# A change to a kernel

A Trainium2 kernel in raw Bass for eight cores. Each change is traced through the code before it is run; then its result is given, and at the end why.

## The inputs

From the reference program:

~~~python
kernel_name = 'mk_conv_preact_d2_conv_nchw256_r2_b7f186'
~~~

The reference program's inputs, by name, type and shape, before any split over the cores:

~~~text
x: float32 [16, 128, 56, 56]
L0_conv_ke_w: float32 [128, 16, 3, 3]
L0_conv_ke_g: float32 [128]
L0_conv_ke_b: float32 [128]
L0_conv_em1_w: float32 [64, 128, 1, 1]
L0_conv_em1_g: float32 [64]
L0_conv_em1_b: float32 [64]
L0_conv_em2_w: float32 [144, 32, 1, 1]
L0_conv_em2_bias: float32 [144]
L0_conv_gn_g: float32 [144]
L0_conv_gn_b: float32 [144]
L0_conv_c1_w: float32 [128, 64, 1, 1]
L0_conv_c1_g: float32 [128]
L0_conv_c1_b: float32 [128]
L0_conv_bn_g: float32 [128]
L0_conv_bn_b: float32 [128]
L0_conv_se1_w: float32 [64, 128, 1, 1]
L0_conv_se1_bias: float32 [64]
L0_conv_se_g: float32 [64]
L0_conv_se_b: float32 [64]
L0_conv_se2_w: float32 [256, 64, 1, 1]
L0_conv_se2_bias: float32 [256]
L1_conv_offset_w: float32 [18, 128, 3, 3]
L1_conv_offset_b: float32 [18]
L1_conv_deform_w: float32 [128, 128, 3, 3]
L1_conv_gn_gamma: float32 [128]
L1_conv_gn_beta: float32 [128]
~~~

## The kernel

This version passes the check below. Parts that the changes do not touch are left out, as marked.

~~~python
from contextlib import ExitStack
import numpy as np
import concourse.bass as bass
from concourse import mybir
from concourse.alu_op_type import AluOpType as ALU
ACT = mybir.ActivationFunctionType
F32 = mybir.dt.float32
F32R = mybir.dt.float32r
BF16 = mybir.dt.bfloat16
I32 = mybir.dt.int32
C = 128
CORES = 8
IMAGES = 2
HW = 56
PIX = HW * HW
PADW = HW + 2
TAPS = 9
ROWS = 8
CHUNKS = HW // ROWS
CPX = ROWS * HW
EPS = 1e-5
BN_SCALE = float(np.float32(1.0) / np.sqrt(np.float32(1.0 + EPS)))
HID = 64
SP = 8
KGROUPS = C // SP
REACH = 2
WIN = 11
TSTEP = WIN - 2 * (REACH + 1)
TILES = (HW - WIN) // TSTEP + 1
EDGE = WIN - REACH - 1
# ... lines 31 to 38 stand in the diff
CROWS = 5
OFFK = 3 * REP + CROWS
HAT_TAPS = 5
HAT_GROUPS = -(-TAPS // HAT_TAPS)
HAT_ONE = HAT_TAPS * WIN
HAT_LOW = 64
HAT_ROWS = HAT_LOW + HAT_ONE
OFF_ROUNDS = ((0, 1, 2, 3), (4, 5, 6))
QUARTER = 32
# ... lines 48 to 54 left out
SLOW_SRC = SLOW_ROWS * HW
# ... lines 56 to 80 left out
    at = tuple(range(n)) if last else SAMPLES_AT
    return [at.index(t)] if t in at else []
SAMPLES_AT = (0, 1, 3, 4, 6, 7)
BANDS = IMAGES * TILES
# ... lines 85 to 90 left out
HATS_AT = (2, 5)
# ... lines 92 to 95 left out
def new_chunks(order):
    need, seen = [], set()
    for s in range(TILES):
        rows = range(START[order[s]], START[order[s]] + SIZE[order[s]])
# ... lines 100 to 103 left out
NEW_CHUNKS = [new_chunks(order) for order in ORDERS]
def ring_uses():
# ... lines 106 to 111 left out
    for s in range(1, BANDS + 1):
        per = 1 if s < BANDS else 2
        for t in range(TAPS):
# ... lines 115 to 117 left out
            if s == BANDS and t in LAST_AT:
                k = LAST_AT.index(t)
                share(s, t, s - 1, 0, range(k * LAST_TAPS, (k + 1) * LAST_TAPS))
        uses[s][TAPS] += [("sample", s - 1, k) for k in pieces_at(band_of(s - 1), TAPS, s == BANDS)]
    share(BANDS, TAPS, BANDS - 1, 1, range(TAPS))
    return uses, work
def hats_at(g, t):
# ... lines 125 to 134 stand in the diff
TAP_ORDER = (0, 5, 6, 7, 8, 1, 2, 3, 4)
PAIR_FIRST, PAIR_SECOND = (1, 3), (2, 4)
PAIR_ADDED = (3, 5)
ADDS = TAPS - 1 - len(PAIR_FIRST)
# ... lines 139 to 153 left out
def work_order():
# ... lines 155 to 171 left out
    for s in range(CHUNKS + 2):
        conv, mixed = s < CHUNKS, 1 <= s <= CHUNKS
# ... lines 174 to 258 left out
ORDER_PLACE = {stage: i for i, stage in enumerate(ORDER_OF_WORK)}
SMALLS = ("x_mean", "w_mean", "rows", "hidden", "logits", "x1_mean", "d_mean", "far")
SMALL = {stage: i for i, stage in enumerate(stage for stage in ORDER_OF_WORK if stage[0] in SMALLS)}
ROOTS = ("x_scale", "w_scale", "x1_scale", "d_scale")
ROOT = {stage: i for i, stage in enumerate(stage for stage in ORDER_OF_WORK if stage[0] in ROOTS)}
# ... lines 264 to 270 stand in the diff
            if latest.get(b) is not None and latest[b] not in before:
                before.append(latest[b])
            latest[b] = use
            taken[b] = len(places)
        places[use] = banks, before
# ... lines 276 to 285 left out
    for stage, *at in ORDER_OF_WORK:
# ... lines 287 to 296 left out
        elif stage == "tap":
            n, c, p = at
            u = c * TAPS + p
            if n == 0:
                take(("tap", n, u), (1, 2, 5)[u % 3])
            else:
                take(("tap", n, u), u % 4 if step is None else side(step))
        elif stage == "off" and at[2] == 0:
            take(("off", *at[:2]), 4 + at[1] if at[0] == 0 else 7)
# ... lines 306 to 313 stand in the diff
            for i, p, taps in CONV_WORK[step][t]:
                if taps[0] == 0:
                    held.add(ring(("conv", i, p)))
                if taps[-1] == TAPS - 1:
                    b = places["conv", i, p][0][0]
# ... lines 319 to 323 left out
BANKS = bank_uses()
class Steps:
    def __init__(self, sem, per):
        self.sem, self.per = sem, per
    def value(self, image, k):
        return image * self.per + k
def build(nc, dram):
    x_d, out_d = dram["x"], dram["out"]
    ctx = ExitStack()
    with ctx:
        def sb(name, shape, dt=F32, scope=ctx):
            return scope.enter_context(nc.sbuf_tensor(name, shape, dt))
        def sem(name, per=0):
            s = ctx.enter_context(nc.semaphore(name))
            return Steps(s, per)
# ... lines 339 to 348 left out
        last_tap = slice(0, KGROUPS)
        inv_hi = sb("inv_hi", [C, TAPS, C], F32R)
        inv_lo = sb("inv_lo", [C, TAPS, C], F32R)
        off_w = sb("off_w", [C, TAPS, REP])
        def_w = sb("def_w", [C, TAPS, C])
        se1_w = sb("se1_w_sb", [C, HID])
# ... lines 355 to 362 stand in the diff
        idle = sb("idle", [C, 4])
        x_0 = sb("x_0", [C, PIX])
        x_1 = sb("x_1", [C, PIX])
        k_im = sb("k_im", [C, PIX])
# ... lines 367 to 391 left out
        far = sb("far", [C, IMAGES * rounds + 2])
# ... lines 393 to 396 left out
        with ExitStack() as early:
            stage = [sb(f"stage_{i}", [STAGED, QUARTERS, n * PADW], scope=early) for i, n in enumerate(staged_rows)]
            vp_0 = sb("vp_0", [C, PADW, PADW], scope=early)
            h_0 = sb("h_0", [C, PIX], F32R, scope=early)
# ... lines 401 to 407 stand in the diff
        xp_of = xp_0, xp
        vp_of = vp_0, vp
        h_of = h_0, h_im
        k_of = d_im, k_im
# ... lines 412 to 415 left out
        R_of = R_0, y_im[:, :].bitcast(BF16)[0:OFFK, 0:PIX]
# ... lines 417 to 432 left out
        pair = [ctx.enter_context(nc.psum_tensor(f"pair{i}", [C, 2, 512], F32)) for i in range(4)]
        bank = [pair[i // 2][:, i % 2, :] for i in range(8)]
# ... lines 435 to 492 left out
        off_mid = sem("off_mid", rounds)
        off_ready = sem("off_ready", rounds)
        off_moved = [sem(f"off_moved_{c}", 16 * 3) for c in range(CHUNKS)]
# ... lines 496 to 507 stand in the diff
        win_read = sem("win_read")
        slot_mm = sem("slot_mm")
        slot_read = sem("slot_read")
# ... lines 511 to 539 left out
        PROD_SLOTS = CHUNKS - len(PAIR_ADDED)
# ... lines 541 to 549 left out
        def s_of(g):
            return field_of(g)[0:SRC]
        def s_tap(q):
            return s_of(q // TAPS)[:, q % TAPS].rearrange("p r w -> p (r w)")
        def group(k):
            return range(WIN_TILES * k, min(WIN_TILES * (k + 1), TILES))
        def across(tiles):
            return slice(START[tiles[0]], START[tiles[-1]] + SIZE[tiles[-1]])
        def part_of(i, p):
            tiles = PARTS[i][p]
# ... lines 560 to 566 stand in the diff
                 (gn3[:], "gn3"), (gsel[:], "gsel"), (ident[:], "ident"), (ones[:], "ones"),
                 (se1_w[:], "se1_w"), (se2_w[:], "se2_w"), (off_w[:], "off_w"), (def_w[:], "def_w"),
                 (far_w[:], "far_w"), (slow_bias[:], "slow_bias")]
        EARLY_LOADS = 11
# ... lines 571 to 577 left out
        def of(n, i):
            first = n % IMAGES * 4 + i
# ... lines 580 to 590 left out
        def offsets_split(engine, ops, n, i, parts, rests):
            rows = len(OFF_ROUNDS[i]) * REP
# ... lines 593 to 596 left out
            ops.tensor_tensor(third, rest, second, ALU.subtract).then_inc(off_ready.sem, 1)
        block = ctx.enter_context(nc.Block())
        @block.sync
        def _(sp):
            def load_x(n):
                for i, (lo, hi) in enumerate(((0, HALF * CPX), (HALF * CPX, PIX))):
                    sp.dma_start(x_of[n][:, lo:hi], x_d[n][:, lo:hi]).then_inc(x_in[n][i].sem, 16)
            def stage_image(n):
                for g, (cs, b) in enumerate(zip(KE_GROUPS[n], KE_BUFFER[n])):
                    if g < 2:
                        sp.wait_ge(xp_ready.sem, xp_ready.value(n, g + 1))
                    if g >= 2:
                        sp.wait_ge(ke_mm.sem, ke_mm.value(n, KE_GROUPS[n][g - 2][-1] + 1))
                    elif n > 0:
                        before = max(i for i, used in enumerate(KE_BUFFER[n - 1]) if used == b)
                        sp.wait_ge(ke_mm.sem, ke_mm.value(n - 1, KE_GROUPS[n - 1][before][-1] + 1))
                    size = (len(cs) * ROWS + 2) * PADW - 2
                    for i in range(QUARTERS):
                        rows = xp_of[n][i * QUARTER:(i + 1) * QUARTER].rearrange("p h w -> p (h w)")
# ... lines 616 to 619 left out
            def load_coords(n):
                sp.wait_ge(r_cleared.sem, n + 1)
                sp.dma_start(R_of[n][3 * REP:OFFK, :], dram["coords"]).then_inc(coords_in.sem, 16)
            def move_offsets(n, parts, R):
                for i, cs in enumerate(OFF_ROUNDS):
                    sp.wait_ge(off_ready.sem, off_ready.value(n, i + 1))
                    for j, c in enumerate(cs):
# ... lines 627 to 632 stand in the diff
                    sp.wait_ge(y2_ready.sem, y2_ready.value(n, end))
                    sp.dma_start(out_d[index][:, at * CPX:end * CPX], d[:, at * CPX:end * CPX]).then_inc(out_stored.sem, 16)
                    at = end
            sp.dma_start(pair_avg[:], dram["pair_avg"]).then_inc(pair_in.sem, 16)
            load_x(0)
# ... lines 638 to 644 stand in the diff
                sp.dma_start(tile, dram[name]).then_inc(late_in.sem, 16)
# ... lines 646 to 651 stand in the diff
            sp.wait_ge(out_stored.sem, stored)
            sp.wait_ge(flag_set.sem, 1)
            with sp.If(sp.value_load(flag_i[0:1, 0:1], min_val=0, max_val=C) > 0):
                sp.dma_start(slow_sel, dram["slow_sel"]).then_inc(slow_in.sem, 16)
                for m in range(IMAGES):
                    move_offsets(IMAGES + m, parts_of[0], R_of[0])
                    store_out(IMAGES + m, d_im, m, (FINISH,))
                sp.wait_ge(out_stored.sem, stored + 16 * IMAGES)
        @block.gpsimd
        def _(pool):
            pool.memset(half_neg[:], -0.5).then_inc(pool_set.sem, 1)
            for im in PADDED:
                for edge in (0, PADW - 1):
                    pool.memset(im[:, edge, :], 0.0).then_inc(pool_set.sem, 1)
# ... lines 666 to 672 stand in the diff
                pool.tensor_tensor(rstd[:, of(n, kind)], var[:, of(n, kind)], half_neg[:], ALU.pow
                                   ).then_inc(gn_rstd.sem, 1)
            def take_wait(i):
# ... lines 676 to 685 left out
            def windows(g, k):
# ... lines 687 to 694 left out
                for j in range(len(group(k))):
                    last = pool.tensor_copy(
                        win[:, w % 2, j * SRC:(j + 1) * SRC].rearrange("p (r w) -> p r w", w=WIN),
                        xp1_of[d][:, y:y + WIN, x + TSTEP * j:x + TSTEP * j + WIN])
                last.then_inc(win_copied.sem, 1)
            def clear_offsets(n):
                pool.wait_ge(x1_moments_ready.sem, n + 1)
                pool.memset(R_of[n][0:3 * REP, :], 0.0).then_inc(r_cleared.sem, 1)
# ... lines 703 to 731 left out
            with pool.If(pool.value_load(flag_i[0:1, 0:1], min_val=0, max_val=C) > 0):
                for m in range(IMAGES):
                    root(m, slow_root(m), GN_X1)
                    pool.wait_ge(xp1_ready.sem, xp1_ready.value(IMAGES + m + 1, 0))
                    for k in range(SLOW_GROUPS):
# ... lines 737 to 740 left out
                        pool.tensor_copy(rows3(win[:, k % 2, 0:WIN_TILES * SLOW_SRC]),
                                         xp1[:, y:y + SLOW_ROWS * WIN_TILES, 1:1 + HW]).then_inc(slow_copied.sem, 1)
# ... lines 743 to 748 left out
        def _(act):
# ... lines 750 to 763 left out
            def k_relu(n, c):
# ... lines 765 to 770 left out
                nc.scalar.activation(chunk(k_of[n], c), bank[BANKS["ke", n, c][0][0]][:, 0:CPX], ACT.Relu, scale=bns[:, 0:1],
                                     bias=vec("ke_b"), accum_out=sums[:, 0, n, c:c + 1]).then_inc(k_ready.sem, 1)
            def v_scale(n, c):
                act.wait_ge(c1_mm.sem, c1_mm.value(n, c + 1))
                nc.scalar.activation(shifted(vp_of[n], 4, c), rows3(bank[BANKS["c1", n, c][0][0]][:, 0:CPX]), ACT.Identity,
                                     scale=bns[:, 1:2], bias=vec("c1_b")).then_inc(v_ready.sem, 1)
            def h_relu(n, c):
# ... lines 778 to 783 left out
                nc.scalar.activation(h_full[:, u % 2, :], z[HID:C], ACT.Relu, scale=bns[HID:C, 2:3],
                                     bias=vec("em1_b")[HID:C]).then_inc(h_read.sem, 1)
            def y_relu(n, c):
                act.wait_ge(added.sem, added.value(n, (c + 1) * ADDS))
                nc.scalar.activation(chunk(y_of[n], c), chunk(y_of[n], c), ACT.Relu, scale=bns[:, 3:4],
                                     bias=vec("bn_b"), accum_out=sums[:, 1, n, c:c + 1]).then_inc(y_ready.sem, 1)
            def y_scale(n, i):
                if i == 0:
                    act.wait_ge(att_chain.sem, att_chain.value(n + 1, 0))
                nc.scalar.activation(chunk(y_of[n], i), chunk(y_of[n], i), ACT.Copy, scale=att[:, 0:1]).then_inc(y_scaled.sem, 1)
            def offsets_first(n, i, place, parts):
                rows = len(OFF_ROUNDS[i]) * REP
                act.wait_ge(off_mm.sem, off_mm.value(n, i + 1))
                nc.scalar.activation(parts[0:rows, 0, i, :], place[0:rows, 0:CPX], ACT.Identity,
                                     bias=vec("offset_b", rows)).then_inc(off_hi.sem, 1)
            def read_sample(i, k):
# ... lines 800 to 802 left out
                act.wait_ge(slot_mm.sem, SLOT["sample", i, k] + 1)
                src = bank[BANKS["sample", i, k][0][0]][:, 0:nt * n]
                to = field_of(i)[:, t0:t0 + nt, :, across(tiles)]
                if len(tiles) == 1:
                    to = to.rearrange("p t r w -> p (t r) w")
                    src = src.rearrange("p (q w) -> p q w", w=SIZE[tiles[0]])
                else:
                    to = to.rearrange("p t r (j w) -> p j (t r) w", j=len(tiles))
                    src = src.rearrange("p (j q w) -> p j q w", j=len(tiles), w=SIZE[tiles[0]])
                nc.scalar.activation(to, src, ACT.Copy, scale=-1.0).then_inc(slot_read.sem, 1)
            def read_conv(i, p):
                b = band_of(i)
                cols, n = part_of(i, p)
                act.wait_ge(slot_mm.sem, SLOT["conv", i, p] + 1)
# ... lines 817 to 842 stand in the diff
                act.wait_ge(logit_ready.sem, n + 1)
                nc.scalar.activation(att[:, 4:6], att[:, 2:4], ACT.Exp).then_inc(exp_ready.sem, 1)
            def finish(n, i, d):
                act.wait_ge(d_scale.sem, n + 1)
                nc.scalar.activation(chunk(d, i), chunk(d, i), ACT.Relu, scale=shift[:, of(n, 2)], bias=shift[:, of(n, 3)]
# ... lines 848 to 872 left out
            with act.If(act.value_load(flag_i[0:1, 0:1], min_val=0, max_val=C) > 0):
                act.wait_ge(late_in.sem, N_LATE)
                for m in range(IMAGES):
# ... lines 876 to 878 left out
                    for c in range(CHUNKS):
                        for t in range(TAPS):
# ... lines 881 to 885 left out
                            nc.scalar.activation(slow_x[0:SLOW_SRC], slow_x[0:SLOW_SRC], ACT.Relu, scale=-1.0,
                                                 bias=1.0).then_inc(slow_hx.sem, 1)
                            for u in range(SLOW_CHUNKS):
                                if u >= 2:
                                    act.wait_ge(slow_s.sem, r * SLOW_CHUNKS + u - 1)
                                nc.scalar.activation(slow_y[0:SLOW_SRC, u % 2, :], bank[1][0:SLOW_SRC, 0:CPX], ACT.Abs,
                                                     bias=slow_bias[:, u:u + 1]).then_inc(slow_ay.sem, 1)
# ... lines 893 to 896 left out
                        nc.scalar.activation(chunk(d_im, c), bank[5][:, 0:CPX], ACT.Copy).then_inc(slow_dv.sem, 1)
# ... lines 898 to 901 left out
        def _(dve):
            def prepare():
                nc.vector.memset(far[:], 0.0).then_inc(vecs_set.sem, 1)
# ... lines 905 to 909 left out
                nc.vector.tensor_tensor(em2_lo[:], em2_w[:], em2_hi[:], ALU.subtract).then_inc(vecs_set.sem, 1)
# ... lines 911 to 983 left out
            def weights(n, part):
# ... lines 985 to 996 left out
                nc.vector.tensor_tensor(inv_lo[:, taps, :], w_full, inv_hi[:, taps, :], ALU.subtract).then_inc(w_ready.sem, 1)
            def tap(n, c, p):
# ... lines 999 to 1004 left out
                elif p in PAIR_SECOND:
                    if c:
                        dve.wait_ge(pair_ready.sem, pair_ready.value(n, (c - 1) * len(PAIR_ADDED) + PAIR_SECOND.index(p) + 1))
# ... lines 1008 to 1016 left out
                if p in PAIR_ADDED:
# ... lines 1018 to 1020 left out
                    nc.vector.tensor_tensor(first, first, prod(n, PROD_SLOTS + j), ALU.add).then_inc(pair_ready.sem, 1)
# ... lines 1022 to 1052 left out
            def x1_sum(n, i):
# ... lines 1054 to 1059 left out
                if i >= 2:
                    c = i - 2
                    dve.wait_ge(x1_ready.sem, x1_ready.value(n, c + 1))
                    last = nc.vector.bn_stats(st[:, c, :], chunk(x, c))
# ... lines 1064 to 1078 left out
            def offsets_rest(n, i, place, parts, rests):
                rows = len(OFF_ROUNDS[i]) * REP
                dve.wait_ge(off_hi.sem, off_hi.value(n, i + 1))
                nc.vector.scalar_tensor_tensor(rests[0:rows, i, :], place[0:rows, 0:CPX], vec("offset_b", rows), parts[0:rows, 0, i, :],
                                               ALU.add, ALU.subtract).then_inc(off_rest.sem, 1)
            def offsets_reach(n, i, parts):
                rows = len(OFF_ROUNDS[i]) * REP
# ... lines 1086 to 1088 left out
            def far_most():
                n = IMAGES * rounds
                dve.wait_ge(far_part.sem, n)
                chain(far_chain, 0)(nc.vector.tensor_reduce(far[:, n:n + 1], far[:, 0:n], AX, ALU.max))
                nc.vector.tensor_scalar(far[:, n + 1:n + 2], far[:, n:n + 1], float(REACH), None, ALU.is_ge
                                        ).then_inc(far_ready.sem, 1)
            def far_flag():
                i = SMALL["far",]
                dve.wait_ge(small_mm.sem, i + 1)
# ... lines 1098 to 1113 stand in the diff
                tiles = group(k)
                place = bank[BANKS["sources", w][0][0]]
                dve.wait_ge(win_mm.sem, w + 1)
                if g:
                    dve.wait_ge(slot_mm.sem, SLOT["sample", g - 1, last_piece(band_of(g - 1), tiles[-1])] + 1)
                nc.vector.tensor_copy(gT[:, tiles[0]:tiles[-1] + 1, :], place[0:SRC, 0:len(tiles) * C].rearrange(
                    "p (j c) -> p j c", c=C)).then_inc(win_read.sem, 1)
            def band_stats(g):
                d, s = divmod(g, TILES)
                b = band_of(g)
                dve.wait_ge(slot_read.sem, SLOT["conv", g, len(PARTS[g]) - 1] + 1)
# ... lines 1125 to 1139 stand in the diff
                    band_stats(g - 3)
                if g == BANDS and t == TAPS:
                    band_stats(g - 2)
                    band_stats(g - 1)
            def d_moments(n):
                dve.wait_ge(d_stats.sem, (n + 1) * TILES)
                moments(chain(d_chain, n), std[:], MV_D, d_moments_ready)
            def d_norm(n, i, j):
# ... lines 1148 to 1153 left out
                nc.vector.tensor_tensor(shift[:, of(n, 3)], vec("gn_beta"), tmp, ALU.subtract).then_inc(d_scale.sem, 1)
# ... lines 1155 to 1184 left out
            with dve.If(dve.value_load(flag_i[0:1, 0:1], min_val=0, max_val=C) > 0):
                for m in range(IMAGES):
                    dve.wait_ge(out_stored.sem, 16 * (sum(len(ends) for ends in OUT_PARTS) + m))
                    for c in range(CHUNKS):
                        got = nc.vector.bn_stats(st[:, c, :], chunk(x_of[m], c))
# ... lines 1190 to 1199 left out
                    for c in range(CHUNKS):
# ... lines 1201 to 1214 left out
                        nc.vector.bn_stats(std[:, c, :], bank[5][:, 0:CPX]).then_inc(slow_stats.sem, 1)
# ... lines 1216 to 1219 left out
        def _(pe):
            mm = nc.tensor.matmul
            def bank_free(*use):
                for kind, *at in BANKS[use][1]:
                    if kind in SMALLS:
                        pe.wait_ge(small_read.sem, SMALL[(kind, *at)] + 1)
# ... lines 1226 to 1231 left out
                    elif kind == "em2":
                        pe.wait_ge(em2_read.sem, em2_read.value(at[0], at[1] + 1))
                    elif kind == "tap":
                        pe.wait_ge(prod_ready.sem, prod_ready.value(at[0], at[1] + 1))
                    elif kind == "off":
                        pe.wait_ge(off_rest.sem, off_rest.value(at[0], at[1] + 1))
# ... lines 1238 to 1244 stand in the diff
                        pe.wait_ge(slot_read.sem, SLOT[(kind, *at)] + 1)
            def keep_clock(times, chunks=0):
                if chunks:
# ... lines 1248 to 1250 left out
            def group_mean(kind, ready, image):
                pe.wait_ge(ready.sem, image + 1)
                mm(small[:, 0:3], pair_avg[:], mv[:, kind, :], start=True, stop=True).then_inc(small_mm.sem, 1)
            def kernel_mean(n):
                pe.wait_ge(w_moments_ready.sem, n + 1)
                mm(small[:, 0:3], gsel[:], mvw[:], start=True, stop=False)
                mm(small[:, 0:3], gsel[last_tap], mvw2, start=False, stop=True).then_inc(small_mm.sem, 1)
            def kernel_rows(n, part):
                pe.wait_ge(diag_ready.sem, diag_ready.value(n, part + 1))
                mm(small[:, 0:3 * C], ones[:], diag[:, 3 * part:3 * part + 3, :].rearrange("p t c -> p (t c)"), start=True, stop=True
                   ).then_inc(small_mm.sem, 1)
            def ke(n, c, row):
# ... lines 1263 to 1269 left out
                for i in range(QUARTERS):
                    seen = stage[KE_BUFFER[n][g]][:, i, :].rearrange("p (h w) -> p h w", w=PADW)[:, top:top + ROWS, 0:HW]
                    last = mm(place[i * QUARTER:(i + 1) * QUARTER, 0:CPX], ke_w[:, i, row, :], seen,
                              start=row == 0, stop=row == COLS - 1)
                if row == COLS - 1:
                    last.then_inc(ke_mm.sem, 1)
# ... lines 1276 to 1280 left out
            def em1(n, c):
# ... lines 1282 to 1285 left out
                mm(o, em1_w[:, 1, :], chunk(k_of[n], c), start=False, stop=True).then_inc(em1_mm.sem, 1)
            def em2(n, c):
                bank_free("em2", n, c)
                pe.wait_ge(h_ready.sem, h_ready.value(n, c + 1))
                first, second = BANKS["em2", n, c][0]
                for o, cols in ((bank[first][:, 0:CPX], slice(0, C)), (bank[second][last_tap, 0:CPX], slice(C, None))):
                    mm(o, em2_hi[:, cols], chunk(h_of[n], c), start=True, stop=False)
                    last = mm(o, em2_lo[:, cols], chunk(h_of[n], c), start=False, stop=True)
                last.then_inc(em2_mm.sem, 1)
            def tap(n, c, p):
# ... lines 1296 to 1302 left out
                mm(place, inv_lo[:, TAP_ORDER[p], :], chunk(h_of[n], c), start=False, stop=True).then_inc(we_mm.sem, 1)
            def attention_hidden(n):
                pe.wait_ge(gap_ready.sem, n + 1)
                mm(small[0:HID, 0:1], se1_w[:], gap[:, 2:3], start=True, stop=True).then_inc(small_mm.sem, 1)
            def attention_logits(n):
                pe.wait_ge(t_ready.sem, n + 1)
                mm(small[:, 0:1], se2_w[:, 0, :], se_t[:, 1:2], start=True, stop=True)
                mm(small[:, 1:2], se2_w[:, 1, :], se_t[:, 1:2], start=True, stop=True).then_inc(small_mm.sem, 1)
            def offsets(n, i, t, x, place):
                if i == 0 and t == 0:
                    pe.wait_ge(xp1_ready.sem, xp1_ready.value(n + 1, 0))
                for j, c in enumerate(OFF_ROUNDS[i]):
                    last = mm(place[j * REP:(j + 1) * REP, 0:CPX], off_w[:, t, :], shifted(x, t, c),
                              start=t == 0, stop=t == TAPS - 1)
                if t == TAPS - 1:
                    last.then_inc(off_mm.sem, 1)
# ... lines 1319 to 1322 left out
            def samples(i, k):
# ... lines 1324 to 1328 left out
                for u, j in enumerate(tiles):
                    last = mm(bank[BANKS["sample", i, k][0][0]][:, u * n:(u + 1) * n], gT[:, j, :],
                              s_of(i)[:, t0:t0 + nt, :, across((j,))], start=True, stop=True)
                last.then_inc(slot_mm.sem, 1)
            def convolution(i, p, taps):
# ... lines 1334 to 1338 left out
                for t in taps:
                    last = mm(bank[BANKS["conv", i, p][0][0]][:, 0:n], def_w[:, t, :], field_of(i)[:, t, :, cols],
                              start=t == 0, stop=t == TAPS - 1)
                if taps[-1] == TAPS - 1:
                    last.then_inc(slot_mm.sem, 1)
            def transposes(g, k):
# ... lines 1345 to 1348 left out
                for j in range(len(group(k))):
                    last = nc.tensor.transpose(place[0:SRC, C * j:C * (j + 1)], win[:, w % 2, SRC * j:SRC * (j + 1)],
                                               ident[:])
                last.then_inc(win_mm.sem, 1)
            def distances(g, a):
# ... lines 1354 to 1378 stand in the diff
                if g and t == 0:
                    pe.wait_ge(p_ready.sem, g * TAPS)
                for kind, i, k in RING[g][t]:
                    if kind == "sample":
# ... lines 1383 to 1412 left out
            with pe.If(pe.value_load(flag_i[0:1, 0:1], min_val=0, max_val=C) > 0):
                pe.wait_ge(p_ready.sem, BANDS * TAPS)
                pe.wait_ge(slot_read.sem, len(SLOT))
                pe.wait_ge(win_read.sem, BANDS * WIN_GROUPS)
                pe.wait_ge(slow_in.sem, 16)
                for m in range(IMAGES):
# ... lines 1419 to 1423 left out
                    for k in range(SLOW_GROUPS):
# ... lines 1425 to 1427 left out
                        for u in range(WIN_TILES):
                            last = nc.tensor.transpose(bank[6][0:SLOW_SRC, C * u:C * (u + 1)],
                                                       win[:, k % 2, SLOW_SRC * u:SLOW_SRC * (u + 1)], ident[:])
                        last.then_inc(slow_win.sem, 1)
                    for c in range(CHUNKS):
                        for t in range(TAPS):
# ... lines 1434 to 1440 left out
                            last.then_inc(slow_bc.sem, 1)
# ... lines 1442 to 1448 left out
                        last.then_inc(slow_conv.sem, 1)
# ... lines 1450 to 1453 left out
def layouts(a):
# ... lines 1455 to 1462 left out
        first = g * per % QUARTER
# ... lines 1464 to 1488 left out
    given = {"offset_b": ob, "em2_bias_a": kb[:C], "em2_bias_b": kb[C:], "se2_bias0": a["se2_bias"][0::2],
             "se2_bias1": a["se2_bias"][1::2], "em1_g": np.tile(a["em1_g"], 2), "em1_b": np.tile(a["em1_b"], 2)}
# ... lines 1491 to 1498 left out
def constants():
# ... lines 1500 to 1512 left out
    def selection(rows, sy, sx):
        s = np.zeros((OFFK, AXES, TAPS, len(sy)), f)
        for a, src in enumerate((sy, sx)):
            for t in range(TAPS):
                for p in range(3):
                    s[p * REP + a * TAPS + t, a, t] = 1.0
# ... lines 1519 to 1537 stand in the diff
    p = np.arange(SLOW_SRC)
    d["slow_sel"] = selection(3, p // HW, p % HW)
    d["slow_bias"] = np.tile(-SLOW_ROWS * np.arange(SLOW_CHUNKS, dtype=f), (SLOW_SRC, 1))
    return d
def kernel(**inputs):
    import concourse.bacc as bacc
    from concourse.bass_utils import run_bass_kernel_spmd as run
    x = np.ascontiguousarray(inputs["x"])
    assert x.shape[0] == CORES * IMAGES
    a = {name.split("_conv_")[1]: np.asarray(v) for name, v in inputs.items() if name != "x"}
# ... lines 1548 to 1557 stand in the diff
    return np.concatenate([r.results[core]["out"] for core in range(CORES)]).reshape(x.shape)
~~~

## The check

Each version is built for the chip and then run in the instruction-level simulator with its race detector on. The run must end, and the outputs must be finite and agree with the reference within bounds. A version can fail by a data race, a semaphore race, a deadlock, NaN or inf, wrong values, a read of memory that it has not written, or a refusal by the build. The simulator fills memory that was never written with NaN and refuses most reads of bytes that still belong to an earlier tile.

## Change 1, to the kernel above

~~~diff
--- before.py
+++ after.py
@@ -31,8 +31,8 @@
 SRC = WIN * WIN
 START = [0] + [EDGE + TSTEP * i for i in range(TILES - 2)] + [HW - EDGE]
 SIZE = [EDGE] + [TSTEP] * (TILES - 2) + [EDGE]
-ORDERS = ([*range(TILES - 4), TILES - 1, *range(TILES - 4, TILES - 1)], [1, 2, 0, *range(3, TILES - 2), TILES - 1, TILES - 2])
-FIELDS = 3
+ORDERS = ([*range(TILES - 2), TILES - 1, TILES - 2], [1, 2, 0, *range(3, 6), TILES - 1, *range(6, TILES - 1)])
+FIELDS = 4
 AXES = 2
 OFFCH = AXES * TAPS
 REP = 32
@@ -125,10 +125,11 @@
     if g == BANDS or t == TAPS:
         return []
     q = g * TAPS + t
-    first = [("dist", g, a) for a in range(AXES)] + [("hats", q)] if q % (TILES * TAPS) == 0 else []
+    first = [("dist", g, 1), ("dist", g + 1, 1), ("dist", g, 0), ("hats", q)] if q % (TILES * TAPS) == 0 else []
     ahead = [("hats", q + 1)] if (q + 1) % (TILES * TAPS) else []
-    if t in HATS_AT and (g + 1) % TILES:
-        ahead += [("dist", g + 1, HATS_AT.index(t))]
+    for a, lead in ((0, 1), (1, 2)):
+        if t == HATS_AT[a] and g % TILES + lead < TILES:
+            ahead += [("dist", g + lead, a)]
     return first + ahead
 RING, CONV_WORK = ring_uses()
 SLOT = {use: i for i, use in enumerate(use for step in RING for at in step for use in at)}
@@ -264,7 +265,6 @@
 def bank_uses():
     places, latest, taken, held = {}, {}, {}, set()
     beside_deform = [0]
-    beside_hats = [0]
     def take(use, *banks):
         before = []
         for b in banks:
@@ -306,8 +306,7 @@
         elif stage == "step":
             step, t = at
             for use in hats_at(step, t):
-                take(use, 2 * (beside_hats[0] % 2), 2 * (beside_hats[0] % 2) + 1)
-                beside_hats[0] += 1
+                take(use, *((use[1] % 2,) if use[0] == "hats" else (2, 3)))
             for use in RING[step][t]:
                 if use[0] == "sample":
                     ring(use)
@@ -355,8 +354,8 @@
         se2_w = sb("se2_w_sb", [HID, 2, C])
         vecs = sb("vecs", [C, len(VECS)])
         gn3 = sb("gn3", [C, 3, TAPS])
-        far_w = sb("far_w", [OFFK, AXES, HAT_GROUPS, HAT_ROWS], BF16)
-        hat_w = sb("hat_w", [HAT_ROWS, AXES, HAT_TAPS, SRC], F32R)
+        far_w = sb("far_w", [OFFK, HAT_GROUPS * HAT_ROWS + TAPS * WIN], BF16)
+        hat_w = sb("hat_w", [HAT_ROWS, HAT_TAPS, SRC], F32R)
         slow_bias = sb("slow_bias", [SLOW_SRC, SLOW_CHUNKS])
         bns = sb("bns", [C, 6])
         half_neg = sb("half_neg", [C, 1])
@@ -401,7 +400,8 @@
             xp_0 = sb("xp_0", [C, PADW, PADW], scope=early)
         fields = sb("fields", [C, s_edge + (FIELDS - 1) * s_mid])
         R_0 = sb("R_0", [OFFK, PIX], BF16)
-        far_of = [sb(f"far_{i}", [HAT_ROWS, AXES, HAT_GROUPS, rows * HW], F32R) for i, rows in enumerate((EDGE, TSTEP))]
+        far_of = [sb(f"far_{i}", [HAT_ROWS, HAT_GROUPS, rows * HW], F32R) for i, rows in enumerate((EDGE, TSTEP))]
+        hats_x = [sb(f"hats_x_{i}", [TAPS * WIN, rows * HW]) for i, rows in enumerate((EDGE, TSTEP))]
         gT = sb("gT", [SRC, TILES, C])
         win = sb("win", [C, 2, WIN_TILES * SRC])
         x_of = x_0, x_1
@@ -496,12 +496,16 @@
         far_part = sem("far_part")
         bc_mm = sem("bc_mm")
         far_mm = sem("far_mm")
+        far_x_mm = sem("far_x_mm")
+        far_x_abs = sem("far_x_abs")
+        hats_x_made = sem("hats_x_made")
+        hats_x_stored = [sem(f"hats_x_stored_{i}") for i in range(2)]
+        hats_x_in = [sem(f"hats_x_in_{i}", 16 * WIN) for i in range(FIELDS)]
         far_hi = sem("far_hi")
         far_first = sem("far_first")
         far_low = sem("far_low")
         hat_w_in = sem("hat_w_in")
         hat_w_set = sem("hat_w_set")
-        hx_ready = sem("hx_ready")
         p_ready = sem("p_ready")
         win_copied = sem("win_copied")
         win_mm = sem("win_mm")
@@ -560,7 +564,9 @@
             return across(tiles), SIZE[band_of(i)] * sum(SIZE[j] for j in tiles)
         def far_hats(g):
             assert g % 2 == 0 or SIZE[band_of(g)] == TSTEP
-            return far_of[g % 2][:, :, :, 0:columns(g)]
+            return far_of[g % 2][:, :, 0:columns(g)]
+        def lines_x(g):
+            return dram["hats"][g % 2][0:WIN * TAPS * columns(g)]
         def columns(g):
             return SIZE[band_of(g)] * HW
         LOADS = [(vecs[:], "vecs"), (ke_w[:], "ke_w"), (c1_w[:], "c1_w"), (em1_w[:], "em1_w"), (em2_w[:], "em2_w"),
@@ -627,6 +633,20 @@
                         for a in range(3):
                             sp.dma_start(R[a * REP:a * REP + OFFCH, c * CPX:(c + 1) * CPX], parts[j * REP:j * REP + OFFCH, a, i, :]
                                          ).then_inc(off_moved[c].sem, 16)
+            def store_hats(g):
+                sp.wait_ge(hats_x_made.sem, g + 1)
+                if g >= 2:
+                    spread = hats_x_in[(g - 2) % FIELDS]
+                    sp.wait_ge(spread.sem, spread.value((g - 2) // FIELDS + 1, 0))
+                sp.dma_start(lines_x(g).rearrange("(m n) -> m n", m=WIN * TAPS), hats_x[g % 2][:, 0:columns(g)]
+                             ).then_inc(hats_x_stored[g % 2].sem, 16)
+            def spread_hats(g):
+                sp.wait_ge(hats_x_stored[g % 2].sem, 16 * (g // 2 + 1))
+                if g >= FIELDS:
+                    sp.wait_ge(slot_mm.sem, SLOT["conv", g - FIELDS, 0] + 1)
+                to = s_of(g).rearrange("p t r w -> p (t r w)")
+                for r in range(WIN):
+                    sp.dma_start(to[r * WIN:(r + 1) * WIN], lines_x(g).rearrange("(c n) -> c n", c=WIN)).then_inc(hats_x_in[g % FIELDS].sem, 16)
             def store_out(n, d, index, ends):
                 at = 0
                 for end in ends:
@@ -638,7 +658,7 @@
             for tile, name in LOADS[:EARLY_LOADS]:
                 sp.dma_start(tile, dram[name]).then_inc(consts_in.sem, 16)
             load_x(1)
-            sp.dma_start(k_im[0:HAT_ROWS, 0:AXES * HAT_TAPS * SRC], dram["hat_w"]).then_inc(hat_w_in.sem, 16)
+            sp.dma_start(k_im[0:HAT_ROWS, 0:HAT_TAPS * SRC], dram["hat_w"]).then_inc(hat_w_in.sem, 16)
             stage_image(0)
             stage_image(1)
             for tile, name in LOADS[EARLY_LOADS:]:
@@ -646,6 +666,11 @@
             for n in range(IMAGES):
                 load_coords(n)
                 move_offsets(n, parts_of[n], R_of[n])
+                store_hats(n * TILES)
+                for g in range(n * TILES, (n + 1) * TILES):
+                    spread_hats(g)
+                    if g + 1 < (n + 1) * TILES:
+                        store_hats(g + 1)
             for n in range(IMAGES):
                 store_out(n, d_of[n], n, OUT_PARTS[n])
             stored = 16 * sum(len(ends) for ends in OUT_PARTS)
@@ -666,7 +691,7 @@
                     pool.memset(im[:, 1:HW + 1, edge:edge + 1], 0.0).then_inc(pool_set.sem, 1)
             pool.wait_ge(pool_set.sem, N_POOL)
             pool.wait_ge(hat_w_in.sem, 16)
-            pool.tensor_copy(hat_w[:].rearrange("p a t s -> p (a t s)"), k_im[0:HAT_ROWS, 0:AXES * HAT_TAPS * SRC]
+            pool.tensor_copy(hat_w[:].rearrange("p t s -> p (t s)"), k_im[0:HAT_ROWS, 0:HAT_TAPS * SRC]
                              ).then_inc(hat_w_set.sem, 1)
             def root(n, i, kind):
                 pool.wait_ge(gn_var.sem, i + 1)
@@ -817,26 +842,25 @@
                 nc.scalar.activation(rows3(d_of[i // TILES])[:, START[b]:START[b] + SIZE[b], cols],
                                      bank[BANKS["conv", i, p][0][0]][:, 0:n].rearrange("p (r w) -> p r w", r=SIZE[b]),
                                      ACT.Copy).then_inc(slot_read.sem, 1)
-            def distances(g, a):
-                act.wait_ge(far_mm.sem, g * AXES + a + 1)
-                both = pair[BANKS["dist", g, a][0][0] // 2][0:HAT_ROWS, :, 0:columns(g)]
-                nc.scalar.activation(far_hats(g)[:, a], both, ACT.Abs).then_inc(far_hi.sem, 1)
-                act.wait_ge(far_hi.sem, g * AXES + a + 1)
+            def distances_y(g):
+                act.wait_ge(far_mm.sem, g + 1)
+                both = pair[BANKS["dist", g, 0][0][0] // 2][0:HAT_ROWS, :, 0:columns(g)]
+                nc.scalar.activation(far_hats(g), both, ACT.Abs).then_inc(far_hi.sem, 1)
+                act.wait_ge(far_hi.sem, g + 1)
                 nc.scalar.activation(both[HAT_LOW:HAT_ROWS], both[HAT_LOW:HAT_ROWS], ACT.Abs).then_inc(far_first.sem, 1)
-            def hat_x(q):
-                act.wait_ge(bc_mm.sem, q + 1)
-                nc.scalar.activation(s_tap(q), bank[BANKS["hats", q][0][0]][0:SRC, 0:columns(q // TAPS)], ACT.Relu, scale=-1.0
-                                     ).then_inc(hx_ready.sem, 1)
+            def hats_of_x(g):
+                act.wait_ge(far_x_mm.sem, g + 1)
+                lines = bank[BANKS["dist", g, 1][0][0]][0:TAPS * WIN, 0:columns(g)]
+                nc.scalar.activation(lines, lines, ACT.Abs).then_inc(far_x_abs.sem, 1)
+                act.wait_ge(far_x_abs.sem, g + 1)
+                if g >= 2:
+                    act.wait_ge(hats_x_stored[g % 2].sem, 16 * (g // 2))
+                nc.scalar.activation(hats_x[g % 2][:, 0:columns(g)], lines, ACT.Relu, scale=-1.0, bias=1.0
+                                     ).then_inc(hats_x_made.sem, 1)
             def step(g, t):
-                far = [use[1:] for use in hats_at(g, t) if use[0] == "dist"]
-                if g < BANDS and t < TAPS and (g * TAPS + t) % (TILES * TAPS) == 0:
-                    for use in far:
-                        distances(*use)
-                    far = []
-                if g < BANDS and t < TAPS:
-                    hat_x(g * TAPS + t)
-                for use in far:
-                    distances(*use)
+                for kind, *use in hats_at(g, t):
+                    if kind == "dist":
+                        (hats_of_x if use[1] else distances_y)(use[0])
                 for kind, i, k in RING[g][t]:
                     (read_sample if kind == "sample" else read_conv)(i, k)
             def exponentials(n):
@@ -1098,16 +1122,18 @@
                 nc.vector.tensor_copy(flag_f[:], small[0:1, 0:1]).then_inc(small_read.sem, 1)
                 dve.wait_ge(small_read.sem, i + 1)
                 nc.vector.tensor_copy(flag_i[:], flag_f[:]).then_inc(flag_set.sem, 1)
-            def distances_low(g, a):
-                dve.wait_ge(far_first.sem, g * AXES + a + 1)
-                first = BANKS["dist", g, a][0][0]
-                low = far_hats(g)[HAT_LOW:HAT_ROWS, a]
-                nc.vector.tensor_tensor(low, pair[first // 2][HAT_LOW:HAT_ROWS, :, 0:columns(g)], low, ALU.subtract
+            def distances_low(g):
+                dve.wait_ge(far_first.sem, g + 1)
+                low = far_hats(g)[HAT_LOW:HAT_ROWS]
+                nc.vector.tensor_tensor(low, pair[BANKS["dist", g, 0][0][0] // 2][HAT_LOW:HAT_ROWS, :, 0:columns(g)], low, ALU.subtract
                                         ).then_inc(far_low.sem, 1)
             def product(q):
                 to = s_tap(q)
-                dve.wait_ge(hx_ready.sem, q + 1)
-                nc.vector.scalar_tensor_tensor(to, bank[BANKS["hats", q][0][1]][0:SRC, 0:columns(q // TAPS)], 0.0, to,
+                if q % TAPS == 0:
+                    spread = hats_x_in[q // TAPS % FIELDS]
+                    dve.wait_ge(spread.sem, spread.value(q // TAPS // FIELDS + 1, 0))
+                dve.wait_ge(bc_mm.sem, q + 1)
+                nc.vector.scalar_tensor_tensor(to, bank[BANKS["hats", q][0][0]][0:SRC, 0:columns(q // TAPS)], 0.0, to,
                                                ALU.min, ALU.mult).then_inc(p_ready.sem, 1)
             def sources(g, k):
                 w = WIN_GROUPS * g + k
@@ -1125,15 +1151,15 @@
                 nc.vector.bn_stats(std[:, s, :], d_of[d][:, START[b] * HW:(START[b] + SIZE[b]) * HW]).then_inc(d_stats.sem, 1)
             def step(g, t):
                 q = g * TAPS + t
-                far = [use[1:] for use in hats_at(g, t) if use[0] == "dist"]
-                if g < BANDS and t < TAPS and q % (TILES * TAPS) == 0:
-                    for use in far:
-                        distances_low(*use)
-                    far = []
+                low = [use[1] for use in hats_at(g, t) if use[0] == "dist" and use[2] == 0]
+                for ahead in low:
+                    if ahead == g:
+                        distances_low(g)
                 if g < BANDS and t < TAPS:
                     product(q)
-                for use in far:
-                    distances_low(*use)
+                for ahead in low:
+                    if ahead > g:
+                        distances_low(ahead)
                 if g < BANDS and t in window_read_at(g):
                     sources(g, window_read_at(g).index(t))
                 if t == STATS_AT and g >= 3:
@@ -1238,7 +1264,7 @@
                     elif kind == "hats":
                         pe.wait_ge(p_ready.sem, at[0] + 1)
                     elif kind == "dist":
-                        pe.wait_ge(far_low.sem, at[0] * AXES + at[1] + 1)
+                        pe.wait_ge((hats_x_made if at[1] else far_low).sem, at[0] + 1)
                     elif kind == "sources":
                         pe.wait_ge(win_read.sem, at[0] + 1)
                     else:
@@ -1354,25 +1380,27 @@
                 d, s = divmod(g, TILES)
                 at, n = START[band_of(g)] * HW, columns(g)
                 bank_free("dist", g, a)
-                if g == 0 and a == 0:
+                if g == 0 and a:
                     pe.wait_ge(hat_w_set.sem, 1)
-                if s == 0:
+                if s == 0 and a:
                     pe.wait_ge(coords_in.sem, 16 * (d + 1))
-                for c in NEW_CHUNKS[d][s]:
-                    pe.wait_ge(off_moved[c].sem, off_moved[c].value(d + 1, 0))
-                first = BANKS["dist", g, a][0][0]
-                for k in range(HAT_GROUPS):
-                    last = mm(pair[first // 2][0:HAT_ROWS, k, 0:n], far_w[:, a, k, :], R_of[d][:, at:at + n], start=True, stop=True)
-                last.then_inc(far_mm.sem, 1)
+                if a:
+                    for c in NEW_CHUNKS[d][s]:
+                        pe.wait_ge(off_moved[c].sem, off_moved[c].value(d + 1, 0))
+                    mm(bank[BANKS["dist", g, a][0][0]][0:TAPS * WIN, 0:n], far_w[:, HAT_GROUPS * HAT_ROWS:], R_of[d][:, at:at + n],
+                       start=True, stop=True).then_inc(far_x_mm.sem, 1)
+                else:
+                    for k in range(HAT_GROUPS):
+                        last = mm(bank[BANKS["dist", g, a][0][k]][0:HAT_ROWS, 0:n], far_w[:, k * HAT_ROWS:(k + 1) * HAT_ROWS],
+                                  R_of[d][:, at:at + n], start=True, stop=True)
+                    last.then_inc(far_mm.sem, 1)
             def hats(q):
                 g, t = divmod(q, TAPS)
                 bank_free("hats", q)
                 if t == 0:
-                    pe.wait_ge(far_low.sem, (g + 1) * AXES)
-                for a in reversed(range(AXES)):
-                    got = mm(bank[BANKS["hats", q][0][1 - a]][0:SRC, 0:columns(g)], hat_w[:, a, t % HAT_TAPS, :],
-                             far_hats(g)[:, a, t // HAT_TAPS], start=True, stop=True)
-                got.then_inc(bc_mm.sem, 1)
+                    pe.wait_ge(far_low.sem, g + 1)
+                mm(bank[BANKS["hats", q][0][0]][0:SRC, 0:columns(g)], hat_w[:, t % HAT_TAPS, :], far_hats(g)[:, t // HAT_TAPS],
+                   start=True, stop=True).then_inc(bc_mm.sem, 1)
             def step(g, t):
                 for use in hats_at(g, t):
                     (distances if use[0] == "dist" else hats)(*use[1:])
@@ -1519,19 +1547,22 @@
                 s[3 * REP, a, t] = (t // 3 if a == 0 else t % 3) - 1 - src
                 s[3 * REP + rows + a, a, t] = 1.0
         return s.reshape(OFFK, OFFCH, len(sy)).astype(bf)
-    far_w = np.zeros((OFFK, AXES, HAT_GROUPS, HAT_ROWS), f)
-    hat_w = np.zeros((HAT_ROWS, AXES, HAT_TAPS, SRC), f)
+    far_w = np.zeros((OFFK, HAT_GROUPS * HAT_ROWS + TAPS * WIN), f)
+    hat_w = np.zeros((HAT_ROWS, HAT_TAPS, SRC), f)
+    def distance(a, t, columns):
+        for part in range(3):
+            far_w[part * REP + a * TAPS + t, columns] = 1.0
+        far_w[3 * REP, columns] = (t // 3 if a == 0 else t % 3) - 1 - np.arange(WIN)
+        far_w[3 * REP + 1 + a, columns] = 1.0
     p = np.arange(SRC)
-    for a, at in enumerate((p // WIN, p % WIN)):
-        for t in range(TAPS):
-            group, k = divmod(t, HAT_TAPS)
-            for first in (0, HAT_LOW):
-                rows = slice(first + k * WIN, first + (k + 1) * WIN)
-                far_w[[part * REP + a * TAPS + t for part in range(3)], a, group, rows] = 1.0
-                far_w[3 * REP, a, group, rows] = (t // 3 if a == 0 else t % 3) - 1 - np.arange(WIN)
-                far_w[3 * REP + 1 + a, a, group, rows] = 1.0
-                hat_w[first + k * WIN + at, a, k, p] = 1.0
-    far_w[3 * REP, :, :, HAT_ONE] = 1.0
+    for t in range(TAPS):
+        group, k = divmod(t, HAT_TAPS)
+        for first in (0, HAT_LOW):
+            rows = first + k * WIN
+            distance(0, t, group * HAT_ROWS + rows + np.arange(WIN))
+            hat_w[rows + p // WIN, k, p] = 1.0
+        distance(1, t, HAT_GROUPS * HAT_ROWS + t + TAPS * np.arange(WIN))
+    far_w[3 * REP, HAT_ONE:HAT_GROUPS * HAT_ROWS:HAT_ROWS] = 1.0
     hat_w[HAT_ONE] = -1.0
     d["far_w"] = far_w.astype(bf)
     d["hat_w"] = hat_w.reshape(HAT_ROWS, -1)
@@ -1548,10 +1579,11 @@
     shared = layouts(a)
     images = x.reshape(CORES, IMAGES, C, PIX)
     shapes = {"x": images[0], **shared}
-    nc = bacc.Bacc("TRN2", target_bir_lowering=False, num_devices=1)
+    nc = bacc.Bacc("TRN2", target_bir_lowering=False, num_devices=1, dynamic_dma_scratch_size=8192)
     dram = {n: nc.dram_tensor(f"in_{n}", v.shape, mybir.dt.from_np(v.dtype), kind="ExternalInput").ap()
             for n, v in shapes.items()}
     dram["out"] = nc.dram_tensor("out", (IMAGES, C, PIX), F32, kind="ExternalOutput").ap()
+    dram["hats"] = nc.dram_tensor("hats", (2, WIN * TAPS * EDGE * HW), F32, kind="Internal").ap()
     build(nc, dram)
     given = [{f"in_{n}": v for n, v in {"x": images[core], **shared}.items()} for core in range(CORES)]
     r = run(nc, given, core_ids=list(range(CORES)))
~~~

### Trace

1. Hunks in the diff's order:
- `ORDERS` and `FIELDS = 4`: band order per image, and a fourth slot in `fields`.
- `hats_at`: `dist` for a=0 leads by one band, for a=1 by two; a new start sequence.
- `bank_uses`: hats take one bank, `q % 2`; dist takes (2, 3).
- `far_w`, `hat_w`, `far_of` lose an axis; `hats_x` is added.
- Semaphores: `far_x_mm`, `far_x_abs`, `hats_x_made`, two `hats_x_stored`, four `hats_x_in` come; `hx_ready` goes.
- SP: `store_hats` and `spread_hats` through DRAM `hats`, and the `hat_w` load.
- Pool: the `hat_w` copy.
- ACT: `distances_y` and `hats_of_x` replace `distances` and `hat_x`.
- DVE: `distances_low`, `product`, step order.
- PE: `bank_free` for dist, `distances`, `hats`.
- Constants `far_w`, `hat_w`; `dynamic_dma_scratch_size=8192`; internal DRAM `hats`.

2. Orders. TSTEP = 5, TILES = 10, EDGE = 8, BANDS = 20. Image 0 is [0..7, 9, 8]; image 1 is [1, 2, 0, 3, 4, 5, 9, 6, 7, 8]. Both are permutations. The 8-row bands sit at g = 0, 8, 12, 16. All are even, so `assert g % 2 == 0 or SIZE[band_of(g)] == TSTEP` holds and `hats_x_1` (280 columns) never receives 448. All are also multiples of 4, so they use slot 0, the only one of size `s_edge`, if slots go by g % FIELDS as the semaphores do. The body of `field_of` is left out.

3. Space. TAPS × 280 × 4 = 10080 bytes if `s_mid` is one middle band. `far_of` goes from 7168 + 4480 = 11648 to 5824, and `hats_x` adds 1792 + 1120 = 2912, so 2912 is saved. `hat_w` saves 2420 and `far_w` 952 − 674 = 278. Net growth is 10080 − 5610 = 4470 bytes. The Trainium skill's SBUF page reserves 16 KiB for DMA descriptors; halving it frees 8192. The old version fitted, so this growth is covered. The printed DMAs all leave from SP, which uses no SBUF descriptor ring.

4. Constants. Column c of the x part is `t + TAPS * np.arange(WIN)`, so PSUM line m = 9c + t. The store writes `(m n)` with m = 99; the spread reads `(c n)` with c = 11, each row holding nine taps of n. Row c lands on partition r·11 + c, whose x index is p % 11. Does that match the old `p % WIN` for axis 1? Yes. For y, `hat_w[rows + p // WIN, k, p]` matches `rows + np.arange(WIN)`. `HAT_ONE:238:119` sets columns 55 and 174, one per group. ACT now forms relu(1 − |d|) directly in F32; the product stays min(|dy| − 1, 0) times it, and samples keep scale −1.0. The values agree.

5. `hats_at` by hand. Step 0, t=0: dist(0,1), dist(1,1), dist(0,0), hats 0, hats 1. At t=2: dist(1,0). At t=5: dist(2,1). At g=7, t=5: dist(9,1); at g=8, t=2: dist(9,0); at g=8, t=5, 8 + 2 < 10 is false. Step 10 starts dist(10,1), dist(11,1), dist(10,0). Each axis therefore runs through g in order, so `far_x_mm`, `hats_x_made`, `far_mm` and `far_low` counts of g + 1 are exact.

6. Can the start lock? PE dist(1,1) waits `hats_x_made` ≥ 1; ACT's `hats_of_x(0)` needs `far_x_mm` ≥ 1, already issued. dist(0,0) waits `hats_x_made` ≥ 2, from `hats_of_x(1)`, which has no store wait for g < 2. Then `distances_y(0)`, `distances_low(0)`, hats 0. DVE's `product(0)` waits for 176 on `hats_x_in[0]`; SP does store 0, then spread 0, with no further wait. It closes.

7. PSUM. hats(q) goes into bank q % 2 and its predecessor there is two products back, released by `p_ready`. dist uses banks 2 and 3 together; an a=1 predecessor is released by `hats_x_made`, after ACT's last read, and an a=0 predecessor by `far_low`, after DVE's read. The in-place Abs is followed by a wait on `far_x_abs`. Output sizes are at most 448 fp32, within one bank. Lines 0–98 are all written before ACT reads them; `distances_y` reads 119 rows of two written banks. No bank conflict shows. The other users' bank choice (`side`, `ring`) is left out; the dist and hats banks remain within the former 0–3.

8. The DRAM bounce. Spread g waits `16 * (g // 2 + 1)` on the parity semaphore: g=3 gives 32, from stores 1 and 3. Store g waits for all of spread g−2: g=6 gives `hats_x_in[0]` at 2 × 176, spreads 0 and 4. So neither DRAM half is overwritten early. The skill's DMA page says ordering comes from the full completion count, and every wait here is on a full count. ACT overwrites `hats_x[g % 2]` after `16 * (g // 2)`; g=11 needs 80, stores 1, 3, 5, 7, 9. Each semaphore's next round begins only after its earlier round is complete.

9. Fields. Spread 4 overwrites field 0. It waits `SLOT["conv", 0, 0] + 1`. Could a part 1 still be reading? Conv columns are at most 448, and the only printed part 1 is `share(BANDS, TAPS, BANDS - 1, 1, ...)`, band 19; spread waits only reach band 15. PE matmuls complete in order, so a part-0 count covers that conv. The sample matmuls precede it, as do ACT's sample writes, through convolution's waits, which are left out. DVE waits 176 before overwriting the hats.

10. Does that wait close a cycle? Spread g is needed by `product` at step g. The ring finishes bands behind the step, and the old three-slot rotation already needed conv g−3 before step g; conv g−4 is earlier still. SP runs `spread_hats(9)` before `load_coords(1)`; spread 9 needs conv 5 and `hats_x_made` 10, both from image 0. Only dist(10,1) and later need image 1's coordinates, so no cycle arises. `store_out` remains last.

11. First writes over early tiles: fields 0–3 are written by DMA after `hats_x_stored`, hence after ACT and PE's dist(0,1), which follows the image 0 offsets and their moves. Ordering for `stage`, read for image 1 too, rests on the omitted work order. The old hat writes started later, after both dists and hats 0.

12. Operand checks. `fields` is created with the F32 default and DRAM `hats` is F32, so SP makes no cast; the skill restricts casting DMAs to GpSimd. The spread keeps partitions in dim 0. Merging `t r w` needs a packed `field_of`, which is left out. `far_of[g % 2]` is rewritten after `far_mm` of a later dist, issued behind all hats of g−2, and matmuls finish in order. `hat_w` and its staging in `k_im` are both 605 columns. `late_in`'s wait for `far_w` is among omitted lines.

13. Weighing: no fault was found in the printed lines. The riskiest access is the DMA into a live field slot, closed by `sp.wait_ge(slot_mm.sem, SLOT["conv", g - FIELDS, 0] + 1)` before it and by DVE's 176 count after it. What remains is hidden aliasing, such as `slow_sel`, or the layout of `field_of`. The version is expected to pass.

Verdict before the run: it passes the check (chance of passing: 81 in 100).

### Result

The version passed the check. It also gave the right result on a Trainium2 chip.

## Why change 1 passed

A near version failed with a semaphore race:

~~~text
SemaphoreRace: SP (I-247) increments semaphore 180:hats_x_in from 176 to 192 and is not ordered after DVE (I-10380)'s wait for it >= 176, which can be met by SP (I-233) (incremented it to 16), SP (I-234) (incremented it to 32), SP (I-235) (incremented it to 48), SP (I-236) (incremented it to 64), SP (I-237) (incremented it to 80), SP (I-238) (incremented it to 96), SP (I-239) (incremented it to 112), SP (I-240) (incremented it to 128), SP (I-241) (incremented it to 144), SP (I-242) (incremented it to 160), SP (I-243) (incremented it to 176) and also by SP (I-234) (incremented it to 32), SP (I-235) (incremented it to 48), SP (I-236) (incremented it to 64), SP (I-237) (incremented it to 80), S [cut]
~~~

From that version to this one:

~~~diff
--- before.py
+++ after.py
@@ -500,6 +500,6 @@
         far_x_abs = sem("far_x_abs")
         hats_x_made = sem("hats_x_made")
-        hats_x_stored = sem("hats_x_stored")
-        hats_x_in = sem("hats_x_in", 16 * WIN)
+        hats_x_stored = [sem(f"hats_x_stored_{i}") for i in range(2)]
+        hats_x_in = [sem(f"hats_x_in_{i}", 16 * WIN) for i in range(FIELDS)]
         far_hi = sem("far_hi")
         far_first = sem("far_first")
@@ -637,14 +637,15 @@
                 sp.wait_ge(hats_x_made.sem, g + 1)
                 if g >= 2:
-                    sp.wait_ge(hats_x_in.sem, hats_x_in.value(g - 1, 0))
+                    spread = hats_x_in[(g - 2) % FIELDS]
+                    sp.wait_ge(spread.sem, spread.value((g - 2) // FIELDS + 1, 0))
                 sp.dma_start(lines_x(g).rearrange("(m n) -> m n", m=WIN * TAPS), hats_x[g % 2][:, 0:columns(g)]
-                             ).then_inc(hats_x_stored.sem, 16)
+                             ).then_inc(hats_x_stored[g % 2].sem, 16)
             def spread_hats(g):
-                sp.wait_ge(hats_x_stored.sem, 16 * (g + 1))
+                sp.wait_ge(hats_x_stored[g % 2].sem, 16 * (g // 2 + 1))
                 if g >= FIELDS:
                     sp.wait_ge(slot_mm.sem, SLOT["conv", g - FIELDS, 0] + 1)
                 to = s_of(g).rearrange("p t r w -> p (t r w)")
                 for r in range(WIN):
-                    sp.dma_start(to[r * WIN:(r + 1) * WIN], lines_x(g).rearrange("(c n) -> c n", c=WIN)).then_inc(hats_x_in.sem, 16)
+                    sp.dma_start(to[r * WIN:(r + 1) * WIN], lines_x(g).rearrange("(c n) -> c n", c=WIN)).then_inc(hats_x_in[g % FIELDS].sem, 16)
             def store_out(n, d, index, ends):
                 at = 0
@@ -854,5 +855,5 @@
                 act.wait_ge(far_x_abs.sem, g + 1)
                 if g >= 2:
-                    act.wait_ge(hats_x_stored.sem, 16 * (g - 1))
+                    act.wait_ge(hats_x_stored[g % 2].sem, 16 * (g // 2))
                 nc.scalar.activation(hats_x[g % 2][:, 0:columns(g)], lines, ACT.Relu, scale=-1.0, bias=1.0
                                      ).then_inc(hats_x_made.sem, 1)
@@ -1130,5 +1131,6 @@
                 to = s_tap(q)
                 if q % TAPS == 0:
-                    dve.wait_ge(hats_x_in.sem, hats_x_in.value(q // TAPS + 1, 0))
+                    spread = hats_x_in[q // TAPS % FIELDS]
+                    dve.wait_ge(spread.sem, spread.value(q // TAPS // FIELDS + 1, 0))
                 dve.wait_ge(bc_mm.sem, q + 1)
                 nc.vector.scalar_tensor_tensor(to, bank[BANKS["hats", q][0][0]][0:SRC, 0:columns(q // TAPS)], 0.0, to,
~~~

The near version broke at the completion count of the spreads. `spread_hats(0)` issues 11 DMAs of 16, giving 176. SP then issues `store_hats(1)` and `spread_hats(1)`; neither waits for spread 0's count or for DVE's `product(0)`.

The near version counted both spreads on one `hats_x_in`. Its message names I-233 to I-243 as taking the count to 176. I-247 is the twelfth increment, so the first DMA of spread 1; it takes the count to 192 and is ordered neither after DVE's wait nor after the increments which that wait counted. Other increments could therefore meet that wait in place of some of spread 0's. The Trainium skill's DMA page states the same rule: two DMAs in flight on one semaphore can satisfy a wait early, so use one semaphore per in-flight slot.

Here `hats_x_in[g % FIELDS]` gives spreads 0 to 3 separate counters. Spread 4 reuses counter 0 only after `SLOT["conv", g - FIELDS, 0] + 1`, downstream of DVE's product on field 0. SP's store 2 has also waited for 176 on that counter. Splitting `hats_x_stored` by parity separates ACT's wait for store g−2 from the neighbouring store. The part of the message shown does not name that counter, and no run shown tests whether it would have raced alone.

The trace in hindsight. Steps 8 and 9 decided it: full counts, and reuse gated by a conv. They never said that one shared counter would fail, so the reason for the split stayed implicit.

Step 6 is false in "with no further wait": `spread_hats(0)` waits for `hats_x_stored[0]` ≥ 16. Step 9 is false in "DVE waits 176 before overwriting the hats" for spread 4: band 4 waits for 2 × 176 = 352. Step 13 repeats that 176 for the reuse of a slot. Step 11 says too much of dist(0,1): it waits for `coords_in` and for the moves in `NEW_CHUNKS[0][0]`, the chunks of band 0's rows, not for all of image 0's moves. SP has only issued the others before store 0. None of these upsets its step's conclusion.

Steps 2, 7, 9, 11 and 12 lean on left-out lines: `field_of`, `ring`, convolution's waits, the work order. The checker's pass settles those doubts for this run; the correct chip result is separate evidence.

To carry over. When a queue issues several DMA groups ahead and a wait counts only some of them, give each group in flight its own semaphore. Check that a counter's next round is issued only after every consumer of its earlier round has passed its wait, or after all the increments that those waits count have landed.
